# A change to a kernel

A Trainium2 kernel in raw Bass. Each change is traced through the code before it is run; then its result is given, and at the end why.

## The inputs

The reference program's inputs, by name, type and shape:

~~~text
L0_attn_x: float32 [2, 2048, 256]
L0_attn_w_qkv: float32 [256, 768]
L0_attn_w_out: float32 [256, 256]
L0_attn_b_out: float32 [256]
L0_ffn_in_proj_w: float32 [768, 256]
L0_ffn_in_proj_b: float32 [768]
L0_ffn_out_proj_w: float32 [256, 256]
L0_ffn_out_proj_b: float32 [256]
L0_ffn_gate_w: float32 [8, 256]
L0_ffn_gate_b: float32 [8]
L0_ffn_expert_w: float32 [8, 256, 256]
L0_ffn_expert_b: float32 [8, 256]
L0_ffn_ln1_w: float32 [256]
L0_ffn_ln1_b: float32 [256]
L0_ffn_ln2_w: float32 [256]
L0_ffn_ln2_b: float32 [256]
~~~

## The kernel

This version passes the check below. Parts that the changes do not touch are left out, as marked.

~~~python
from contextlib import ExitStack
import functools
import numpy as np
import concourse.bass as bass
from concourse import mybir
F32 = mybir.dt.float32
BF16 = mybir.dt.bfloat16
U32 = mybir.dt.uint32
ALU = mybir.AluOpType
ACT = mybir.ActivationFunctionType
AX_X = mybir.AxisListType.X
P = 128
E = 256
EC = E // P
B, N = 2, 2048
H, DH = 16, 16
DV = DH + 1
TB = N // P
NT = B * TB
GT = 4
GQ = GT * P
GB = TB // GT
NG = B * GB
HJ = 4
NE = 8
SLOTS = 6
KR = SLOTS * DH
NPART = 3
EPARTS = (0, 1, 2, 0, 1, 0)
STACKS = ((0, 0, 3, 0), (0, 3, 1, 0), (0, 4, 2, 0), (1, 0, 2, 0), (1, 2, 3, 0), (1, 5, 1, 0))
KRING = GB
QRING = 2
VRUN = 2
PB = VRUN * HJ
NEG = -1.0e30
EPS = 1e-5
LEAD = GT
TAIL = NT - GT
ORDER = (0, 1, 2, 3, 4, 5, 6, 7)
HALVED = (0, 7)
LATE = [GT * s + u for s in ORDER for u in range(GT)]
JOBS = [(s, hg, j0, GT // (1 + (s in HALVED))) for s in ORDER for j0 in ((0, GT // 2) if s in HALVED else (0,))
        for hg in range(H // HJ)]
NJ = len(JOBS)
def place(J):
    return ORDER.index(JOBS[J][0])
def first_diag(J):
    return GT * (JOBS[J][0] % GB)
def key_tiles(J):
    s, hg, j0, nj = JOBS[J]
    return first_diag(J) + j0 + nj
def key_tiles_before(J):
    return sum(key_tiles(x) for x in range(J))
def key_tile_at(g):
    J = 0
    while g >= key_tiles(J):
        g -= key_tiles(J)
        J += 1
    return J, g
def keys_groups(J):
    return JOBS[J][0] % GB + 1
def heads_together(cols):
    return HJ if cols == P else HJ // 2 if cols == 2 * P else 1
@functools.lru_cache(None)
def mx_list(J):
    s, hg, j0, nj = JOBS[J]
    out = []
    for c in range(keys_groups(J)):
        for j in range(j0, j0 + nj):
            cols = (j + 1) * P if c == s % GB else GQ
            n = heads_together(cols)
            out += [(c, j, h, n, cols) for h in range(0, HJ, n)]
    return out
def st_tiles(J, kb):
    s, hg, j0, nj = JOBS[J]
    return max(j0, kb - first_diag(J)), j0 + nj
@functools.lru_cache(None)
def st_list(J):
    out = []
    for kb in range(key_tiles(J)):
        lo, hi = st_tiles(J, kb)
        n = heads_together((hi - lo) * P)
        out += [(kb, h, n, (hi - lo) * P) for h in range(0, HJ, n)]
    return out
def st_last(J, kb):
    return max(i for i, x in enumerate(st_list(J)) if x[0] <= kb)
def tiles_before(J):
    return sum(x[3] for x in JOBS[:J])
def pair_count(pair):
    return sum(1 for x in range(pair % 4, pair + 1, 4) if x * 2 // GT != GB)
def loads_before(J, c):
    return sum(1 for x in range(J) if key_tiles(x) > GT * c)
def last_job(place_, u=GT - 1):
    return max((J for J in range(NJ) if place(J) == place_ and JOBS[J][2] <= u < JOBS[J][2] + JOBS[J][3]), default=-1)
def early_set(T):
    return T if T < LEAD else 0
def early_prior(T):
    return -1 if T < LEAD else 0 if T == LEAD else T - 1
def early_count(T):
    return 1 if T < LEAD else T - LEAD + 2
def late_set(T):
    return max(T - TAIL, 0)
def late_prior(T):
    return T - 1 if T <= TAIL else -1
def late_count(T):
    return T + 1 if T <= TAIL else 1
def dense_count(T):
    return T - SPARSE + 1 if T <= TAIL else 1
BANKS = 7
SHARE = {"mx": 3, "st": 3, "stage": 4}
EMPTIES = {"w_m": "w_mc", "w_o": "w_oc", "a_xT": "a_xTc", "a_q": "a_qc", "a_s": "a_exp", "a_pT": "a_pTc", "a_y": "a_yc", "a_o": "a_res", "r_rT": "r_rTc",
# ... lines 112 to 114 left out
EMPTIED_FOR = {reader: filler for filler, reader in EMPTIES.items()}
KBYTES = {"load_x": 256, "load_qk": 512, "load_out": 256, "load_in": 768, "load_b0": 128, "load_b1": 128, "load_b2": 640,
# ... lines 117 to 119 left out
INDIRECT = {"s_g": 2200, "b_g1": 2200, "b_g2": 2200, "t_sc": 2200}
SETTLE = {"PE": 200, "ACT": 150, "DVE": 150, "POOL": 120, "SP": 1700}
SPARSE = 24
CHUNK = 8
CHUNKS = SPARSE // CHUNK
BLOCKS = 2 * CHUNK + NE - 1
def stage_steps():
    rows = {}
    def add(name, T, engine, ns, *before):
        turn = {"a": -1.0, "d": 5.0, "f": 6.0, "g": 7.0, "w": -2.0}.get(name[0], 0.0) - (name[:4] == "load")
        if name[0] not in "dfg":
            turn -= 5
        rows[name, T] = engine, ns, T + turn + sum(x[0][0] == name[0] and x[1] == T for x in rows) / 32, \
            [x for x in before if x[1] >= 0]
# ... lines 134 to 138 left out
    add("w_eb", 0, "DVE", 1200, ("load_moe", 0))
# ... lines 140 to 154 left out
    for T in range(NT):
# ... lines 156 to 199 left out
    for T in range(NT):
# ... lines 201 to 235 left out
        if T < SPARSE:
# ... lines 237 to 247 left out
            add("b_load", T, "SP", 450, ("f_st", T), ("h_aff2", T - 1))
            add("b_g1", T, "POOL", 1300, ("t_tab", c), ("s_st", u + BLOCKS - 1), ("b_load", T))
            add("b_g2", T, "POOL", 1300, ("b_g1", T))
# ... lines 251 to 254 left out
            if i == CHUNK - 1:
# ... lines 256 to 262 left out
                for x in range(BLOCKS):
                    add("s_w", u + x, "SP", 900, ("t_tab", c), ("s_e", u + x - 2), ("w_o", 0))
                    add("s_g", u + x, "POOL", 1300, ("t_id", c), ("f_st", last), ("s_T", u + x - 2))
                    add("s_T", u + x, "PE", 215, ("s_g", u + x), ("s_e", u + x - 1))
                    add("s_Tc", u + x, "ACT", 300, ("s_T", u + x), ("s_e", u + x - 2))
                    add("s_e", u + x, "PE", 900, ("s_Tc", u + x), ("s_w", u + x))
                    add("s_ec", u + x, "ACT", 300, ("s_e", u + x), ("s_st", u + x - 2))
# ... lines 270 to 272 left out
            add("h_load", T, "SP", 450, ("b_g2", T), ("st0", tile), ("h_store", T - 1))
            add("h_st", T, "DVE", 330, ("b_g2", T))
# ... lines 275 to 317 left out
    def add(name, J, engine, ns, rank, *before):
        rows[name, J] = engine, ns, rank, [x for x in before if x[1] >= 0]
    for J in range(NJ):
        (s, hg, j0, nj), nk, length = JOBS[J], key_tiles(J), turn[J + 1] - turn[J]
# ... lines 322 to 326 left out
        for i, (c, j, h, heads, cols) in enumerate(mx_list(J)):
# ... lines 328 to 340 left out
        for i, (kb, h, heads, cols) in enumerate(st_list(J)):
# ... lines 342 to 361 left out
def kind_of(step):
    return step[0] if step[0] in SHARE else "stage"
# ... lines 364 to 371 left out
    for step, (_, _, _, before) in rows.items():
        before = set(before)
# ... lines 374 to 392 left out
        for engine, steps in open_steps.items() if best is None else ():
# ... lines 394 to 404 left out
        engine, ns, _, _ = rows[step]
# ... lines 406 to 428 left out
def build(nc, windows, cs, w_qk_t, w_out, in_t, in_b, wo_t, gate_t, exp_t, exp_b, rows, gate_b, out):
    order, use = plan()
    x0_dram = nc.dram_tensor("x0_scratch", (NT * P, E), F32, kind="Internal").ap()
    v_dram = nc.dram_tensor("v_scratch", (NT * P, H * DV), F32, kind="Internal").ap()
    acc_dram = nc.dram_tensor("acc_scratch", (SPARSE * P, E), F32, kind="Internal").ap()
    x1_dram = [nc.dram_tensor(f"x1{c}_scratch", (CHUNK * P, E), F32, kind="Internal").ap() for c in range(CHUNKS)]
    ys_dram = [nc.dram_tensor(f"ys{c}_scratch", (BLOCKS * P, E), F32, kind="Internal").ap() for c in range(CHUNKS)]
    id_dram = [nc.dram_tensor(f"id{c}_scratch", (BLOCKS * P, 2), U32, kind="Internal").ap() for c in range(CHUNKS)]
    parts_dram = nc.dram_tensor("parts_scratch", (NT * NPART * 2 * E, P), BF16, kind="Internal").ap()
    with ExitStack() as ctx:
        def sb(name, shape, dt=F32):
            return ctx.enter_context(nc.sbuf_tensor(name, shape, dt))
        def sem(name):
            return ctx.enter_context(nc.semaphore(name))
        small = sb("small", [P, 358])
        small_taken = 0
        def narrow(width):
            nonlocal small_taken
            small_taken += width
            return small[:, small_taken - width:small_taken]
        def four(width):
            return [narrow(width) for _ in range(4)]
# ... lines 451 to 466 left out
        b_out, b_v, b_op, g1, b1, g2, b2 = (rowv[:, i, :] for i in range(7))
        gathering = sb("gathering", [P, 4096])
        room_taken = 0
        def lodge(width):
            nonlocal room_taken
            room_taken += width
            return gathering[:, room_taken - width:room_taken]
        wslot = [lodge(EC * E).rearrange("p (c d) -> p c d", c=EC) for _ in range(2)]
        xslot, yslot = [lodge(E) for _ in range(2)], [lodge(E) for _ in range(2)]
# ... lines 476 to 480 left out
        before = hotR_before[:, CHUNK * 2 * NE:].rearrange("p (i e) -> p i e", i=CHUNK)
# ... lines 482 to 487 left out
        placed, own, ids = lodge(2 * CHUNK).bitcast(U32), lodge(4 * CHUNK).bitcast(U32), lodge(2 * BLOCKS).bitcast(U32)
        own = own.rearrange("p (i k o) -> p i k o", i=CHUNK, k=2)
        tab_w = lodge(BLOCKS).bitcast(mybir.dt.int32)
        accB, x0B, stB, mvB, rstdB, veB = lodge(E), lodge(E), lodge(6), lodge(2), lodge(1), lodge(1)
# ... lines 492 to 494 left out
        qs = sb("qs", [P, H * QRING * GQ], BF16)
        ks = sb("ks", [P, H * KRING * GQ], BF16)
        qs5 = qs[:, :].rearrange("p (r j h t) -> p r j h t", r=QRING, j=GT, h=H)
        ks5 = ks[:, :].rearrange("p (r j h t) -> p r j h t", r=KRING, j=GT, h=H)
# ... lines 499 to 504 left out
        nmp = sb("nmp", [P, P], BF16)
        nmT = sb("nmT", [NPART * GT * HJ, P], BF16)
# ... lines 507 to 512 left out
        def carve(name, width):
            nonlocal taken
            taken += width
            return [sb(name, [P, width])[:, :]] + [x[:, taken - width:taken] for x in early_room]
# ... lines 517 to 542 left out
        def halves(x):
            return x.rearrange("p (c t) -> p c t", c=EC)
# ... lines 545 to 561 left out
        eb = acc[0][0:NE, :]
# ... lines 563 to 570 left out
        bank = [ctx.enter_context(nc.psum_tensor(f"bank{i}", [P, 512], F32)) for i in range(8)]
        obank = bank[BANKS]
        def ps(*step):
            return bank[use[step][0]]
        filled = [sem(f"filled{b}") for b in range(BANKS)]
        emptied = [sem(f"emptied{b}") for b in range(BANKS)]
        def fill(*step):
            b, n = use[step]
            return filled[b], n
        def drain(*step):
            b, n = use[step]
            return emptied[b], n
        qk_loaded, out_loaded, in_loaded = sem("qk_loaded"), sem("out_loaded"), sem("in_loaded")
        b0_loaded, b1_loaded, b2_loaded = sem("b0_loaded"), sem("b1_loaded"), sem("b2_loaded")
        moe_loaded, ones_loaded, ones_rest = sem("moe_loaded"), sem("ones_loaded"), sem("ones_rest")
        consts, rows_set, scaled = sem("consts"), sem("rows_set"), sem("scaled")
        nm_ready, part0_ready, rest_ready, part1_ready, nmp_ready = (
            sem(x) for x in ("nm_ready", "part0_ready", "rest_ready", "part1_ready", "nmp_ready"))
        nm_loaded = sem("nm_loaded")
# ... lines 590 to 600 left out
        PAIR = 2 * 3 * 16
# ... lines 602 to 607 left out
        def split(T):
            return (first_parts_ready, T + 1) if T < LEAD else (parts_ready, T - LEAD + 1)
# ... lines 610 to 623 left out
        eb_loaded, eb_step, ebp_loaded = sem("eb_loaded"), sem("eb_step"), sem("ebp_loaded")
        wp_step = sem("wp_step")
        lists_ready, dummy_stored = sem("lists_ready"), sem("dummy_stored")
        hot_ready, hot12_ready, hotsum_ready, dg_ready = (
            sem(x) for x in ("hot_ready", "hot12_ready", "hotsum_ready", "dg_ready"))
        tab_step, x1_stored, ids_stored, ids_loaded = (
            sem(x) for x in ("tab_step", "x1_stored", "ids_stored", "ids_loaded"))
        acc_stored = sem("acc_stored")
        wslot_loaded, xslot_loaded, yslot_stored = (
            [sem(f"{x}{i}") for i in range(2)] for x in ("wslot_loaded", "xslot_loaded", "yslot_stored"))
        acc_loaded, gathered, hotR_step = (sem(x) for x in ("acc_loaded", "gathered", "hotR_step"))
        back_dve, back_pool, back_out = (sem(x) for x in ("back_dve", "back_pool", "back_out"))
        LISTS, TABS = 6, 12
        CONSTS, MOE_LOADS = 15, 5
        block = ctx.enter_context(nc.Block())
        @block.sync
        def _(sp):
            def x0_in_dram(T):
                return x0_stored[early_set(T)], 16 * early_count(T)
            for step in order:
# ... lines 644 to 670 left out
                elif name == "load_moe":
                    for dst, src in ((wo[:, :, :], wo_t.rearrange("(c p) d -> p c d", p=P)),
                                     (gw[:, :, :], gate_t.rearrange("(c p) d -> p c d", p=P)),
                                     (gb_sb[:, :], gate_b)):
                        sp.dma_start(dst, src).then_inc(moe_loaded, 16)
                    sp.dma_start(eb, exp_b).then_inc(eb_loaded, 16)
                elif name == "load_ebp":
                    sp.wait_ge(consts, CONSTS)
                    sp.wait_ge(eb_step, 4)
                    for i, a in enumerate(EPARTS):
                        sp.dma_start(ebp[i * NE:(i + 1) * NE, :], eparts[:, a * E:(a + 1) * E]).then_inc(ebp_loaded, 16)
                elif name == "load_ew":
                    sp.wait_ge(*fill("w_o", 0))
# ... lines 684 to 686 left out
                elif name == "load_dummy":
                    sp.wait_ge(lists_ready, LISTS)
                    for x in id_dram:
                        sp.dma_start(x.rearrange("(p t) o -> p (t o)", p=P), ids).then_inc(dummy_stored, 16)
                elif name == "f_st":
                    sp.wait_ge(*drain("f_b", T))
                    sp.wait_ge(x1_ready, T + 1)
                    sp.dma_start(x1_dram[T // CHUNK][T % CHUNK * P:(T % CHUNK + 1) * P, :], x1[0]).then_inc(x1_stored, 16)
                    sp.dma_start(acc_dram[T * P:(T + 1) * P, :], rD[0]).then_inc(acc_stored, 16)
                elif name == "t_id":
                    sp.wait_ge(ids_stored, 16 * 2 * CHUNK * (T + 1))
# ... lines 698 to 710 left out
                elif name == "s_st":
                    u, t = T, T % BLOCKS
                    sp.wait_ge(*drain("s_e", u))
                    sp.dma_start(ys_dram[u // BLOCKS][t * P:(t + 1) * P, :], yslot[u % 2]).then_inc(yslot_stored[u % 2], 16)
                elif name == "b_load":
                    sp.wait_ge(acc_stored, 16 * (T + 1))
                    if T:
                        sp.wait_ge(back_dve, 7 * (T - 1) + 4)
                    sp.dma_start(accB, acc_dram[T * P:(T + 1) * P, :]).then_inc(acc_loaded, 16)
# ... lines 720 to 723 left out
                elif name == "ones_later":
# ... lines 725 to 728 left out
                    sp.dma_start(ones[:, GT:, :], ones[:, 0:1, :].broadcast_to([NPART, (KRING - 1) * GT, H * P]))\
                        .then_inc(ones_rest, 16)
# ... lines 731 to 763 left out
                elif name[:3] == "qst":
# ... lines 765 to 772 left out
                    sp.dma_start(qs5[slot * DH:(slot + n) * DH, T // GT % QRING, T % GT],
# ... lines 774 to 792 left out
                elif name == "nm_st":
                    J = T
                    s, hg, j0, nj = JOBS[J]
                    sp.wait_ge(*drain("nm_T", J))
                    for j in range(nj):
                        sp.dma_start(qs5[KR:KR + NPART, place(J) % QRING, j0 + j, hg * HJ:(hg + 1) * HJ, :],
                                     nmT[j * NPART * HJ:(j + 1) * NPART * HJ, :]).then_inc(nm_loaded, 16)
# ... lines 800 to 815 left out
                elif name == "h_load":
                    tile = LATE[T]
                    sp.wait_ge(*x0_in_dram(tile))
                    sp.wait_ge(gathered, 32 * (T + 1))
                    if T:
                        sp.wait_ge(back_out, 16 * T)
                    sp.dma_start(x0B, x0_dram[tile * P:(tile + 1) * P, :]).then_inc(acc_loaded, 16)
                elif name == "h_store":
                    sp.wait_ge(back_dve, 7 * T + 7)
                    sp.dma_start(out[LATE[T] * P:(LATE[T] + 1) * P, :], x0B).then_inc(back_out, 16)
                elif name == "g_store":
# ... lines 827 to 833 left out
            sp.wait_ge(back_out, 16 * SPARSE)
        @block.gpsimd
        def _(pool):
# ... lines 837 to 853 left out
            for step in order:
# ... lines 855 to 928 left out
                elif name == "t_sc":
                    pool.wait_ge(tab_step, TABS * (T + 1))
                    pool.wait_ge(dummy_stored, 16 * CHUNKS)
# ... lines 932 to 934 left out
                elif name == "s_g":
                    u, t = T, T % BLOCKS
                    pool.wait_ge(ids_loaded, 16 * (u // BLOCKS + 1))
                    pool.wait_ge(x1_stored, 16 * CHUNK * (u // BLOCKS + 1))
                    if u >= 2:
                        pool.wait_ge(*fill("s_T", u - 2))
                    pool.indirect_dma_start(xslot[u % 2], None, x1_dram[u // BLOCKS], bass.IndirectOffsetOnAxis(
                        ap=ids[:, 2 * t:2 * t + 1], axis=0)).then_inc(xslot_loaded[u % 2], 16)
                elif name in ("b_g1", "b_g2"):
                    k = int(name[3]) - 1
                    u = (T // CHUNK + 1) * BLOCKS - 1
                    if k == 0:
                        pool.wait_ge(tab_step, TABS * (T // CHUNK + 1))
                        pool.wait_ge(acc_loaded, 32 * T + 16)
                        for x in (u - 1, u):
                            pool.wait_ge(yslot_stored[x % 2], 16 * (x // 2 + 1))
                    else:
                        pool.wait_ge(gathered, 32 * T + 16)
                    pool.indirect_dma_start(accB, None, ys_dram[T // CHUNK], bass.IndirectOffsetOnAxis(
                        ap=placed[:, 2 * (T % CHUNK) + k:2 * (T % CHUNK) + k + 1], axis=0), compute_op=ALU.add)\
                        .then_inc(gathered, 16)
                elif name == "h_rstd2":
                    pool.wait_ge(back_dve, 7 * T + 2)
                    if T:
                        pool.wait_ge(back_pool, 5 * T)
# ... lines 960 to 962 left out
                elif name == "h_xb":
                    if T == 0:
                        pool.wait_ge(b2_loaded, 16)
                    pool.wait_ge(acc_loaded, 32 * T + 32)
                    pool.wait_ge(back_pool, 5 * T + 2)
                    pool.tensor_tensor(x0B, x0B, b2, ALU.add).then_inc(back_pool, 1)
                elif name == "h_rstd3":
                    pool.wait_ge(back_dve, 7 * T + 6)
                    pool.wait_ge(back_pool, 5 * T + 3)
                    pool.tensor_scalar(veB, mvB[:, 1:2], EPS, None, ALU.add).then_inc(back_pool, 1)
# ... lines 973 to 1006 left out
        def _(act):
            def copy(o, i, scale=1.0):
                return nc.scalar.activation(o, i, ACT.Copy, scale=scale)
            for step in order:
# ... lines 1011 to 1034 left out
                elif name == "nm_Tc":
                    J = T
                    act.wait_ge(*fill("nm_T", J))
                    if J:
                        act.wait_ge(nm_loaded, 16 * tiles_before(J))
# ... lines 1040 to 1042 left out
                elif name == "o_evac":
                    J = T
# ... lines 1045 to 1095 left out
                elif name == "s_ec":
                    u = T
                    act.wait_ge(*fill("s_e", u))
                    if u >= 2:
                        act.wait_ge(yslot_stored[u % 2], 16 * (u // 2))
                    t = u % BLOCKS
                    act.wait_ge(ids_loaded, 16 * (u // BLOCKS + 1))
                    copy(yslot[u % 2], bk[:, 0:E], ids[:, 2 * t + 1:2 * t + 2].bitcast(F32)).then_inc(emptied[b], 1)
                elif name in ("f_e1c", "f_e3c"):
                    k = int(name[3])
# ... lines 1106 to 1113 left out
        def _(dve):
            v = nc.vector
            for step in order:
# ... lines 1117 to 1141 left out
                elif name in ("nm_b", "nm_c", "nm_d", "nm_e"):
                    nj = JOBS[T][3]
                    whole, rest = (x[:, 0:nj * HJ].rearrange("p (j h) -> p j h", j=nj) for x in (nm, nmd))
                    part = [nmp[:, 0:nj * NPART * HJ].rearrange("p (j a h) -> p j a h", j=nj, a=NPART)[:, :, a, :]
# ... lines 1146 to 1326 left out
                    def spread(x, n):
                        return x.unsqueeze(1).broadcast_to([P, n, NE])
# ... lines 1329 to 1344 left out
                elif name == "w_eb":
                    part = [eparts[:, a * E:(a + 1) * E] for a in range(NPART)]
                    dve.wait_ge(eb_loaded, 16)
                    v.tensor_copy(part[0], eb).then_inc(eb_step, 1)
                    dve.wait_ge(eb_step, 1)
                    v.tensor_tensor(eb, eb, part[0], ALU.subtract).then_inc(eb_step, 1)
                    dve.wait_ge(eb_step, 2)
                    v.tensor_copy(part[1], eb).then_inc(eb_step, 1)
                    dve.wait_ge(eb_step, 3)
                    v.tensor_tensor(part[2], eb, part[1], ALU.subtract).then_inc(eb_step, 1)
# ... lines 1355 to 1396 left out
                elif name == "f_gt":
                    dve.wait_ge(top_ready, T + 1)
                    if T == 0:
                        dve.wait_ge(lists_ready, LISTS)
                    elif T % CHUNK == 0:
                        dve.wait_ge(ids_stored, 16 * 2 * T)
                    v.tensor_copy(own[:, T % CHUNK, :, 1].bitcast(F32), top8[:, 0:2]).then_inc(dg_ready, 1)
                elif name == "t_tab":
# ... lines 1405 to 1411 left out
                    if T:
                        dve.wait_ge(gathered, 32 * CHUNK * T)
                        dve.wait_ge(tab_step, n0)
                    v.tensor_scalar(tab_c, bk[:, 0:NE], 1.0 / P, None, ALU.mult).then_inc(emptied[b], 1)
                    dve.wait_ge(*drain("t_cnt", T))
                    v.tensor_tensor(G, tab_c.unsqueeze(2).broadcast_to(by_e), iota8.unsqueeze(1).broadcast_to(by_e),
# ... lines 1418 to 1445 left out
                elif name in ("f_e0c", "f_e2c"):
# ... lines 1447 to 1452 left out
                    v.scalar_tensor_tensor(out=acc[f], in0=bk[:, E:2 * E], scalar=wts[f][:, 2 * k + 1:2 * k + 2],
                                           in1=acc[f], op0=ALU.mult, op1=ALU.add).then_inc(emptied[b], 1)
                elif name == "h_st":
                    dve.wait_ge(gathered, 32 * (T + 1))
                    if T:
                        dve.wait_ge(back_dve, 7 * T)
                    v.bn_stats(stB, accB).then_inc(back_dve, 1)
                elif name == "h_mv":
                    dve.wait_ge(back_dve, 7 * T + 1)
                    v.bn_aggr(mvB, stB).then_inc(back_dve, 1)
                elif name == "h_norm2":
                    dve.wait_ge(back_dve, 7 * T + 2)
                    v.scalar_tensor_tensor(out=accB, in0=accB, scalar=mvB[:, 0:1], in1=g2, op0=ALU.subtract,
                                           op1=ALU.mult).then_inc(back_dve, 1)
                elif name == "h_aff2":
                    dve.wait_ge(back_dve, 7 * T + 3)
                    dve.wait_ge(back_pool, 5 * T + 3)
                    v.scalar_tensor_tensor(out=x0B, in0=accB, scalar=rstdB[:, 0:1], in1=x0B, op0=ALU.mult,
                                           op1=ALU.add).then_inc(back_dve, 1)
                elif name == "h_zst":
                    dve.wait_ge(back_dve, 7 * T + 4)
                    v.bn_stats(stB, x0B).then_inc(back_dve, 1)
                elif name == "h_zmv":
                    dve.wait_ge(back_dve, 7 * T + 5)
                    v.bn_aggr(mvB, stB).then_inc(back_dve, 1)
                elif name == "h_norm3":
                    dve.wait_ge(back_pool, 5 * T + 5)
                    v.tensor_scalar(x0B, x0B, mvB[:, 0:1], rstdB[:, 0:1], ALU.subtract, ALU.mult)\
                        .then_inc(back_dve, 1)
                elif name == "g_y":
                    dve.wait_ge(esum_ready, T - SPARSE + 1)
# ... lines 1484 to 1517 left out
        def _(pe):
# ... lines 1519 to 1521 left out
            for step in order:
# ... lines 1523 to 1529 left out
                if name == "mx":
# ... lines 1531 to 1548 left out
                    for x in range(heads):
                        head = hg * HJ + h + x
                        last = mm(bk[:, x * cols:(x + 1) * cols].rearrange("p (n t) -> p n t", t=P),
                                  qs5[0:KR, pos % QRING, j, head, :], ks5[0:KR, kslot, 0:cols // P, head, :],
# ... lines 1553 to 1560 left out
                elif name == "st":
# ... lines 1562 to 1566 left out
                    if J == i == 0:
                        pe.wait_ge(ones_loaded, 16)
                    if i == 0 and place(J) == 1 and hg == 0:
                        pe.wait_ge(ones_rest, 16)
                    if i == 0:
                        pe.wait_ge(nm_loaded, 16 * tiles_before(J + 1))
# ... lines 1573 to 1576 left out
                    for x in range(heads):
                        head = hg * HJ + h + x
                        last = mm(bk[:, x * cols:(x + 1) * cols].rearrange("p (n t) -> p n t", t=P),
                                  ks5[0:KR + NPART, kslot, kb % GT, head, :],
                                  qs5[0:KR + NPART, place(J) % QRING, lo:hi, head, :],
# ... lines 1582 to 1739 left out
def kernel(L0_attn_x, L0_attn_w_qkv, L0_attn_w_out, L0_attn_b_out, L0_ffn_in_proj_w, L0_ffn_in_proj_b,
# ... lines 1741 to 1775 left out
    args = [nc.dram_tensor(n, a.shape, mybir.dt.from_np(a.dtype), kind="ExternalInput").ap()
            for n, a in arrays.items()]
    args.append(nc.dram_tensor("out", (NT * P, E), F32, kind="ExternalOutput").ap())
# ... lines 1779 to 1782 left out
~~~

## The check

Each version is built for the chip and then run in the instruction-level simulator with its race detector on. The run must end, and the outputs must be finite and agree with the reference within bounds. A version can fail by a data race, a semaphore race, a deadlock, NaN or inf, wrong values, a read of memory that it has not written, or a refusal by the build. The simulator fills memory that was never written with NaN and refuses most reads of bytes that still belong to an earlier tile.

## Change 1, to the kernel above

~~~diff
--- before.py
+++ after.py
@@ -84,8 +84,6 @@
     return out
 def st_last(J, kb):
     return max(i for i, x in enumerate(st_list(J)) if x[0] <= kb)
-def tiles_before(J):
-    return sum(x[3] for x in JOBS[:J])
 def pair_count(pair):
     return sum(1 for x in range(pair % 4, pair + 1, 4) if x * 2 // GT != GB)
 def loads_before(J, c):
@@ -117,7 +115,7 @@
           "load_moe": 300, "load_ew": 2048, "st0": 128, "vstore": 136, "pst": 384, "d_load": 128, "g_load": 128,
           "g_store": 128, "f_st": 256, "t_id": 100, "s_w": 256, "s_st": 128, "b_load": 128, **{f"{'qk'[x[0]]}st{k % 3}": 64 * x[2] for k, x in enumerate(STACKS)},
           **{f"kh{hg}{k}": 16 * STACKS[3 + k][2] for k in range(3) for hg in range(H // HJ)}, **{f"vload{c}": 136 for c in range(GB)}}
-INDIRECT = {"s_g": 2200, "b_g1": 2200, "b_g2": 2200, "t_sc": 2200}
+INDIRECT = {"s_g": 3600, "b_g1": 4000, "b_g2": 5000, "t_sc": 3600}
 SETTLE = {"PE": 200, "ACT": 150, "DVE": 150, "POOL": 120, "SP": 1700}
 SPARSE = 24
 CHUNK = 8
@@ -136,7 +134,7 @@
         add(name, 0, "SP", 1600 if name == "load_moe" else 500,
             *[("kst2", GT - 1)] * (name in late_loads), *[("w_o", 0)] * (name == "load_ew"))
         rows[name, 0] = *rows[name, 0][:2], -6.99 + k / 8, rows[name, 0][3]
-    add("w_eb", 0, "DVE", 1200, ("load_moe", 0))
+    add("w_eb", 0, "DVE", 1200, ("load_moe", 0), ("load_ew", 0), ("w_scale", 0))
     add("load_ebp", 0, "SP", 2700, ("w_eb", 0))
     rows["w_eb", 0] = *rows["w_eb", 0][:2], -0.5, rows["w_eb", 0][3]
     rows["load_ebp", 0] = *rows["load_ebp", 0][:2], -0.5, rows["load_ebp", 0][3]
@@ -245,9 +243,9 @@
             add("f_st", T, "SP", 900, ("f_acc0", T))
             i = T % CHUNK
             last = c * CHUNK + CHUNK - 1
-            add("b_load", T, "SP", 450, ("f_st", T), ("h_aff2", T - 1))
-            add("b_g1", T, "POOL", 1300, ("t_tab", c), ("s_st", u + BLOCKS - 1), ("b_load", T))
-            add("b_g2", T, "POOL", 1300, ("b_g1", T))
+            add("b_load", T, "SP", 450, ("f_st", T), ("h_aff2", T - 2), ("s_st", u + BLOCKS - 1))
+            add("b_g1", T, "POOL", 1900, ("t_tab", c), ("s_st", u + BLOCKS - 1), ("b_load", T))
+            add("b_g2", T, "POOL", 1900, ("b_g1", T))
             back = c * CHUNK + CHUNK - 1 + 6 + 1.2 + (2.6 + 0.5 * i if c < CHUNKS - 1 else 1.3 + 0.25 * i)
             rows["b_load", T] = *rows["b_load", T][:2], back - 0.3, rows["b_load", T][3]
             rows["b_g1", T] = *rows["b_g1", T][:2], back - 0.2, rows["b_g1", T][3]
@@ -263,15 +261,15 @@
                 for x in range(BLOCKS):
                     add("s_w", u + x, "SP", 900, ("t_tab", c), ("s_e", u + x - 2), ("w_o", 0))
                     add("s_g", u + x, "POOL", 1300, ("t_id", c), ("f_st", last), ("s_T", u + x - 2))
-                    add("s_T", u + x, "PE", 215, ("s_g", u + x), ("s_e", u + x - 1))
+                    add("s_T", u + x, "PE", 215, ("s_g", u + x), ("s_Tc", u + x - 1))
                     add("s_Tc", u + x, "ACT", 300, ("s_T", u + x), ("s_e", u + x - 2))
                     add("s_e", u + x, "PE", 900, ("s_Tc", u + x), ("s_w", u + x))
-                    add("s_ec", u + x, "ACT", 300, ("s_e", u + x), ("s_st", u + x - 2))
+                    add("s_ec", u + x, "ACT", 300, ("s_e", u + x), ("s_st", u + x - 2), *[("h_store", c * CHUNK - 1)] * (x < 2))
                     add("s_st", u + x, "SP", 900, ("s_ec", u + x))
                     for k, name in enumerate(("s_w", "s_g", "s_T", "s_Tc", "s_e", "s_ec", "s_st")):
                         rows[name, u + x] = *rows[name, u + x][:2], base + 0.1 + (2.5 if c < CHUNKS - 1 else 1.2) * x / BLOCKS + k / 100, rows[name, u + x][3]
-            add("h_load", T, "SP", 450, ("b_g2", T), ("st0", tile), ("h_store", T - 1))
-            add("h_st", T, "DVE", 330, ("b_g2", T))
+            add("h_load", T, "SP", 450, ("st0", tile), ("h_store", T - 2), ("s_st", u + BLOCKS - 1))
+            add("h_st", T, "DVE", 330, ("b_g2", T), ("h_norm3", T - 1))
             add("h_mv", T, "DVE", 100, ("h_st", T))
             add("h_rstd2", T, "POOL", 950, ("h_mv", T))
             add("h_xb", T, "POOL", 700, ("h_load", T), ("h_rstd2", T))
@@ -488,13 +486,14 @@
         placed, own, ids = lodge(2 * CHUNK).bitcast(U32), lodge(4 * CHUNK).bitcast(U32), lodge(2 * BLOCKS).bitcast(U32)
         own = own.rearrange("p (i k o) -> p i k o", i=CHUNK, k=2)
         tab_w = lodge(BLOCKS).bitcast(mybir.dt.int32)
-        accB, x0B, stB, mvB, rstdB, veB = lodge(E), lodge(E), lodge(6), lodge(2), lodge(1), lodge(1)
+        accB, x0B = [lodge(E), yslot[0]], [lodge(E), yslot[1]]
+        stB, mvB, rstdB, veB = lodge(6), lodge(2), lodge(1), lodge(1)
         assert room_taken <= 4096
         wqkt = ew[:, 0, 0:2 * EC * E].rearrange("p (c d) -> p c d", c=2 * EC)
         woutn = ew[:, 1, 0:EC * E].rearrange("p (c d) -> p c d", c=EC)
         qs = sb("qs", [P, H * QRING * GQ], BF16)
         ks = sb("ks", [P, H * KRING * GQ], BF16)
-        qs5 = qs[:, :].rearrange("p (r j h t) -> p r j h t", r=QRING, j=GT, h=H)
+        qs6 = qs[:, :].rearrange("p (r g j h t) -> p r g j h t", r=QRING, g=H // HJ, j=GT, h=HJ)
         ks5 = ks[:, :].rearrange("p (r j h t) -> p r j h t", r=KRING, j=GT, h=H)
         ones = ks[KR:KR + NPART, :].rearrange("p (n c) -> p n c", n=KRING * GT)
         vcur = sb("vcur", [P, TB, HJ, DV])
@@ -582,7 +581,7 @@
             return emptied[b], n
         qk_loaded, out_loaded, in_loaded = sem("qk_loaded"), sem("out_loaded"), sem("in_loaded")
         b0_loaded, b1_loaded, b2_loaded = sem("b0_loaded"), sem("b1_loaded"), sem("b2_loaded")
-        moe_loaded, ones_loaded, ones_rest = sem("moe_loaded"), sem("ones_loaded"), sem("ones_rest")
+        moe_loaded, ones_loaded = sem("moe_loaded"), sem("ones_loaded")
         consts, rows_set, scaled = sem("consts"), sem("rows_set"), sem("scaled")
         nm_ready, part0_ready, rest_ready, part1_ready, nmp_ready = (
             sem(x) for x in ("nm_ready", "part0_ready", "rest_ready", "part1_ready", "nmp_ready"))
@@ -621,9 +620,9 @@
             sem(x) for x in ("x0fb_ready", "y_ready", "st2_ready", "mv2_ready", "ve2_ready", "rstd2_ready"))
         xh2_ready, z_ready, st3_ready, mv3_ready, ve3_ready, rstd3_ready, ob_ready = (
             sem(x) for x in ("xh2_ready", "z_ready", "st3_ready", "mv3_ready", "ve3_ready", "rstd3_ready", "ob_ready"))
-        eb_loaded, eb_step, ebp_loaded = sem("eb_loaded"), sem("eb_step"), sem("ebp_loaded")
+        ebp_loaded = sem("ebp_loaded")
         wp_step = sem("wp_step")
-        lists_ready, dummy_stored = sem("lists_ready"), sem("dummy_stored")
+        lists_ready = sem("lists_ready")
         hot_ready, hot12_ready, hotsum_ready, dg_ready = (
             sem(x) for x in ("hot_ready", "hot12_ready", "hotsum_ready", "dg_ready"))
         tab_step, x1_stored, ids_stored, ids_loaded = (
@@ -631,11 +630,17 @@
         acc_stored = sem("acc_stored")
         wslot_loaded, xslot_loaded, yslot_stored = (
             [sem(f"{x}{i}") for i in range(2)] for x in ("wslot_loaded", "xslot_loaded", "yslot_stored"))
-        acc_loaded, gathered, hotR_step = (sem(x) for x in ("acc_loaded", "gathered", "hotR_step"))
-        back_dve, back_pool, back_out = (sem(x) for x in ("back_dve", "back_pool", "back_out"))
+        hotR_step = sem("hotR_step")
+        acc_loaded, residual_loaded, gathered, back_out = (
+            [sem(f"{x}{i}") for i in range(2)] for x in ("acc_loaded", "residual_loaded", "gathered", "back_out"))
+        back_dve, back_pool = sem("back_dve"), sem("back_pool")
         LISTS, TABS = 6, 12
-        CONSTS, MOE_LOADS = 15, 5
+        CONSTS, MOE_LOADS = 15, 6
         block = ctx.enter_context(nc.Block())
+        def blocks_stored(engine, T):
+            last = (T // CHUNK + 1) * BLOCKS - 1
+            for x in (last - 1, last):
+                engine.wait_ge(yslot_stored[x % 2], 16 * (x // 2 + 1))
         @block.sync
         def _(sp):
             def x0_in_dram(T):
@@ -673,10 +678,10 @@
                                      (gw[:, :, :], gate_t.rearrange("(c p) d -> p c d", p=P)),
                                      (gb_sb[:, :], gate_b)):
                         sp.dma_start(dst, src).then_inc(moe_loaded, 16)
-                    sp.dma_start(eb, exp_b).then_inc(eb_loaded, 16)
+                    sp.dma_start(eb, exp_b).then_inc(moe_loaded, 16)
                 elif name == "load_ebp":
                     sp.wait_ge(consts, CONSTS)
-                    sp.wait_ge(eb_step, 4)
+                    sp.wait_ge(scaled, 2 + 4)
                     for i, a in enumerate(EPARTS):
                         sp.dma_start(ebp[i * NE:(i + 1) * NE, :], eparts[:, a * E:(a + 1) * E]).then_inc(ebp_loaded, 16)
                 elif name == "load_ew":
@@ -687,7 +692,7 @@
                 elif name == "load_dummy":
                     sp.wait_ge(lists_ready, LISTS)
                     for x in id_dram:
-                        sp.dma_start(x.rearrange("(p t) o -> p (t o)", p=P), ids).then_inc(dummy_stored, 16)
+                        sp.dma_start(x.rearrange("(p t) o -> p (t o)", p=P), ids).then_inc(ids_loaded, 16)
                 elif name == "f_st":
                     sp.wait_ge(*drain("f_b", T))
                     sp.wait_ge(x1_ready, T + 1)
@@ -714,9 +719,10 @@
                     sp.dma_start(ys_dram[u // BLOCKS][t * P:(t + 1) * P, :], yslot[u % 2]).then_inc(yslot_stored[u % 2], 16)
                 elif name == "b_load":
                     sp.wait_ge(acc_stored, 16 * (T + 1))
-                    if T:
-                        sp.wait_ge(back_dve, 7 * (T - 1) + 4)
-                    sp.dma_start(accB, acc_dram[T * P:(T + 1) * P, :]).then_inc(acc_loaded, 16)
+                    if T >= 2:
+                        sp.wait_ge(back_dve, 7 * (T - 2) + 4)
+                    blocks_stored(sp, T)
+                    sp.dma_start(accB[T % 2], acc_dram[T * P:(T + 1) * P, :]).then_inc(acc_loaded[T % 2], 16)
                 elif name == "ones":
                     sp.wait_ge(rows_set, 2)
                     sp.dma_start(ones[:, 1:GT, :], ones[:, 0:1, :].broadcast_to([NPART, GT - 1, H * P]))\
@@ -726,8 +732,9 @@
                         sp.wait_ge(*drain("r_v", x))
                         for stored in (x0_stored, parts_stored, v_stored):
                             sp.wait_ge(stored[x], 16)
+                    sp.wait_ge(ones_loaded, 16)
                     sp.dma_start(ones[:, GT:, :], ones[:, 0:1, :].broadcast_to([NPART, (KRING - 1) * GT, H * P]))\
-                        .then_inc(ones_rest, 16)
+                        .then_inc(ones_loaded, 16)
                 elif name == "st0":
                     sp.wait_ge(x0_ready, T + 1)
                     sp.dma_start(x0_dram[T * P:(T + 1) * P, :], x0[e]).then_inc(x0_stored[e], 16)
@@ -770,7 +777,7 @@
                     if pair >= 4:
                         sp.wait_ge(q_loaded[pair % 4], PAIR * (pair // 4))
                     r0 = tile * (NPART * 2 * E) + a * E
-                    sp.dma_start(qs5[slot * DH:(slot + n) * DH, T // GT % QRING, T % GT],
+                    sp.dma_start(qs6[slot * DH:(slot + n) * DH, T // GT % QRING, :, T % GT],
                                  parts_dram[r0:r0 + n * E, :].rearrange("(d h) t -> d h t", h=H))\
                         .then_inc(q_loaded[pair % 4], 16)
                 elif name[:5] == "vload":
@@ -794,9 +801,8 @@
                     J = T
                     s, hg, j0, nj = JOBS[J]
                     sp.wait_ge(*drain("nm_T", J))
-                    for j in range(nj):
-                        sp.dma_start(qs5[KR:KR + NPART, place(J) % QRING, j0 + j, hg * HJ:(hg + 1) * HJ, :],
-                                     nmT[j * NPART * HJ:(j + 1) * NPART * HJ, :]).then_inc(nm_loaded, 16)
+                    sp.dma_start(qs6[KR:KR + NPART, place(J) % QRING, hg, j0:j0 + nj].rearrange("a j h t -> a (j h t)"),
+                                 nmT[0:nj * NPART * HJ, :]).then_inc(nm_loaded, 16)
                 elif name in ("d_load", "g_load"):
                     tile = LATE[T]
                     sp.wait_ge(*x0_in_dram(tile))
@@ -816,13 +822,13 @@
                 elif name == "h_load":
                     tile = LATE[T]
                     sp.wait_ge(*x0_in_dram(tile))
-                    sp.wait_ge(gathered, 32 * (T + 1))
-                    if T:
-                        sp.wait_ge(back_out, 16 * T)
-                    sp.dma_start(x0B, x0_dram[tile * P:(tile + 1) * P, :]).then_inc(acc_loaded, 16)
+                    if T >= 2:
+                        sp.wait_ge(back_out[T % 2], 16 * (T // 2))
+                    blocks_stored(sp, T)
+                    sp.dma_start(x0B[T % 2], x0_dram[tile * P:(tile + 1) * P, :]).then_inc(residual_loaded[T % 2], 16)
                 elif name == "h_store":
                     sp.wait_ge(back_dve, 7 * T + 7)
-                    sp.dma_start(out[LATE[T] * P:(LATE[T] + 1) * P, :], x0B).then_inc(back_out, 16)
+                    sp.dma_start(out[LATE[T] * P:(LATE[T] + 1) * P, :], x0B[T % 2]).then_inc(back_out[T % 2], 16)
                 elif name == "g_store":
                     sp.wait_ge(ob_ready, T - SPARSE + 1)
                     sp.dma_start(out[LATE[T] * P:(LATE[T] + 1) * P, :], x0f[f]).then_inc(out_stored[f], 16)
@@ -831,7 +837,8 @@
                     sp.wait_ge(done[early_set(x)], 16 * early_count(x))
             for T in range(TAIL, NT):
                 sp.wait_ge(out_stored[late_set(T)], 16 * dense_count(T))
-            sp.wait_ge(back_out, 16 * SPARSE)
+            for x in range(2):
+                sp.wait_ge(back_out[x], 16 * (SPARSE // 2))
         @block.gpsimd
         def _(pool):
             pool.memset(idf[:, :], 0.0).then_inc(consts, 1)
@@ -928,13 +935,14 @@
                     pool.memset(ids, 0).then_inc(lists_ready, 1)
                 elif name == "t_sc":
                     pool.wait_ge(tab_step, TABS * (T + 1))
-                    pool.wait_ge(dummy_stored, 16 * CHUNKS)
+                    if T == 0:
+                        pool.wait_ge(ids_loaded, 16 * CHUNKS)
                     for x in range(2 * CHUNK):
                         pool.indirect_dma_start(id_dram[T], bass.IndirectOffsetOnAxis(ap=placed[:, x:x + 1], axis=0),
                                                 own[:, x // 2, x % 2, :], None).then_inc(ids_stored, 16)
                 elif name == "s_g":
                     u, t = T, T % BLOCKS
-                    pool.wait_ge(ids_loaded, 16 * (u // BLOCKS + 1))
+                    pool.wait_ge(ids_loaded, 16 * (CHUNKS + u // BLOCKS + 1))
                     pool.wait_ge(x1_stored, 16 * CHUNK * (u // BLOCKS + 1))
                     if u >= 2:
                         pool.wait_ge(*fill("s_T", u - 2))
@@ -942,17 +950,15 @@
                         ap=ids[:, 2 * t:2 * t + 1], axis=0)).then_inc(xslot_loaded[u % 2], 16)
                 elif name in ("b_g1", "b_g2"):
                     k = int(name[3]) - 1
-                    u = (T // CHUNK + 1) * BLOCKS - 1
                     if k == 0:
                         pool.wait_ge(tab_step, TABS * (T // CHUNK + 1))
-                        pool.wait_ge(acc_loaded, 32 * T + 16)
-                        for x in (u - 1, u):
-                            pool.wait_ge(yslot_stored[x % 2], 16 * (x // 2 + 1))
+                        pool.wait_ge(acc_loaded[T % 2], 16 * (T // 2 + 1))
+                        blocks_stored(pool, T)
                     else:
-                        pool.wait_ge(gathered, 32 * T + 16)
-                    pool.indirect_dma_start(accB, None, ys_dram[T // CHUNK], bass.IndirectOffsetOnAxis(
+                        pool.wait_ge(gathered[T % 2], 32 * (T // 2) + 16)
+                    pool.indirect_dma_start(accB[T % 2], None, ys_dram[T // CHUNK], bass.IndirectOffsetOnAxis(
                         ap=placed[:, 2 * (T % CHUNK) + k:2 * (T % CHUNK) + k + 1], axis=0), compute_op=ALU.add)\
-                        .then_inc(gathered, 16)
+                        .then_inc(gathered[T % 2], 16)
                 elif name == "h_rstd2":
                     pool.wait_ge(back_dve, 7 * T + 2)
                     if T:
@@ -963,9 +969,9 @@
                 elif name == "h_xb":
                     if T == 0:
                         pool.wait_ge(b2_loaded, 16)
-                    pool.wait_ge(acc_loaded, 32 * T + 32)
+                    pool.wait_ge(residual_loaded[T % 2], 16 * (T // 2 + 1))
                     pool.wait_ge(back_pool, 5 * T + 2)
-                    pool.tensor_tensor(x0B, x0B, b2, ALU.add).then_inc(back_pool, 1)
+                    pool.tensor_tensor(x0B[T % 2], x0B[T % 2], b2, ALU.add).then_inc(back_pool, 1)
                 elif name == "h_rstd3":
                     pool.wait_ge(back_dve, 7 * T + 6)
                     pool.wait_ge(back_pool, 5 * T + 3)
@@ -1036,7 +1042,7 @@
                     J = T
                     act.wait_ge(*fill("nm_T", J))
                     if J:
-                        act.wait_ge(nm_loaded, 16 * tiles_before(J))
+                        act.wait_ge(nm_loaded, 16 * J)
                     nj = JOBS[J][3]
                     rows_nm = NPART * nj * HJ
                     copy(nmT[0:rows_nm, :], bk[0:rows_nm, 0:P // 2].bitcast(BF16)).then_inc(emptied[b], 1)
@@ -1098,8 +1104,10 @@
                     act.wait_ge(*fill("s_e", u))
                     if u >= 2:
                         act.wait_ge(yslot_stored[u % 2], 16 * (u // 2))
+                    if u >= BLOCKS and u % BLOCKS < 2:
+                        act.wait_ge(back_out[1], 16 * (u // BLOCKS * CHUNK // 2))
                     t = u % BLOCKS
-                    act.wait_ge(ids_loaded, 16 * (u // BLOCKS + 1))
+                    act.wait_ge(ids_loaded, 16 * (CHUNKS + u // BLOCKS + 1))
                     copy(yslot[u % 2], bk[:, 0:E], ids[:, 2 * t + 1:2 * t + 2].bitcast(F32)).then_inc(emptied[b], 1)
                 elif name in ("f_e1c", "f_e3c"):
                     k = int(name[3])
@@ -1142,7 +1150,7 @@
                 elif name in ("nm_b", "nm_c", "nm_d", "nm_e"):
                     nj = JOBS[T][3]
                     whole, rest = (x[:, 0:nj * HJ].rearrange("p (j h) -> p j h", j=nj) for x in (nm, nmd))
-                    part = [nmp[:, 0:nj * NPART * HJ].rearrange("p (j a h) -> p j a h", j=nj, a=NPART)[:, :, a, :]
+                    part = [nmp[:, 0:nj * NPART * HJ].rearrange("p (a j h) -> p a j h", j=nj, a=NPART)[:, a]
                             for a in range(NPART)]
                     if name == "nm_b":
                         if T == 0:
@@ -1344,14 +1352,14 @@
                         v.tensor_tensor(slots[:, 5, :], wrest, slots[:, 3, :], ALU.subtract).then_inc(wp_step, 1)
                 elif name == "w_eb":
                     part = [eparts[:, a * E:(a + 1) * E] for a in range(NPART)]
-                    dve.wait_ge(eb_loaded, 16)
-                    v.tensor_copy(part[0], eb).then_inc(eb_step, 1)
-                    dve.wait_ge(eb_step, 1)
-                    v.tensor_tensor(eb, eb, part[0], ALU.subtract).then_inc(eb_step, 1)
-                    dve.wait_ge(eb_step, 2)
-                    v.tensor_copy(part[1], eb).then_inc(eb_step, 1)
-                    dve.wait_ge(eb_step, 3)
-                    v.tensor_tensor(part[2], eb, part[1], ALU.subtract).then_inc(eb_step, 1)
+                    dve.wait_ge(moe_loaded, 16 * MOE_LOADS)
+                    v.tensor_copy(part[0], eb).then_inc(scaled, 1)
+                    dve.wait_ge(scaled, 2 + 1)
+                    v.tensor_tensor(eb, eb, part[0], ALU.subtract).then_inc(scaled, 1)
+                    dve.wait_ge(scaled, 2 + 2)
+                    v.tensor_copy(part[1], eb).then_inc(scaled, 1)
+                    dve.wait_ge(scaled, 2 + 3)
+                    v.tensor_tensor(part[2], eb, part[1], ALU.subtract).then_inc(scaled, 1)
                 elif name == "f_acc0":
                     dve.wait_ge(*fill("f_b", T))
                     dve.wait_ge(x1_ready, T + 1)
@@ -1410,7 +1418,8 @@
                     for x in range(CHUNK):
                         dve.wait_ge(*drain("f_rk", T * CHUNK + x))
                     if T:
-                        dve.wait_ge(gathered, 32 * CHUNK * T)
+                        for x in range(2):
+                            dve.wait_ge(gathered[x], 16 * CHUNK * T)
                         dve.wait_ge(tab_step, n0)
                     v.tensor_scalar(tab_c, bk[:, 0:NE], 1.0 / P, None, ALU.mult).then_inc(emptied[b], 1)
                     dve.wait_ge(*drain("t_cnt", T))
@@ -1453,31 +1462,31 @@
                     v.scalar_tensor_tensor(out=acc[f], in0=bk[:, E:2 * E], scalar=wts[f][:, 2 * k + 1:2 * k + 2],
                                            in1=acc[f], op0=ALU.mult, op1=ALU.add).then_inc(emptied[b], 1)
                 elif name == "h_st":
-                    dve.wait_ge(gathered, 32 * (T + 1))
+                    dve.wait_ge(gathered[T % 2], 32 * (T // 2 + 1))
                     if T:
                         dve.wait_ge(back_dve, 7 * T)
-                    v.bn_stats(stB, accB).then_inc(back_dve, 1)
+                    v.bn_stats(stB, accB[T % 2]).then_inc(back_dve, 1)
                 elif name == "h_mv":
                     dve.wait_ge(back_dve, 7 * T + 1)
                     v.bn_aggr(mvB, stB).then_inc(back_dve, 1)
                 elif name == "h_norm2":
                     dve.wait_ge(back_dve, 7 * T + 2)
-                    v.scalar_tensor_tensor(out=accB, in0=accB, scalar=mvB[:, 0:1], in1=g2, op0=ALU.subtract,
+                    v.scalar_tensor_tensor(out=accB[T % 2], in0=accB[T % 2], scalar=mvB[:, 0:1], in1=g2, op0=ALU.subtract,
                                            op1=ALU.mult).then_inc(back_dve, 1)
                 elif name == "h_aff2":
                     dve.wait_ge(back_dve, 7 * T + 3)
                     dve.wait_ge(back_pool, 5 * T + 3)
-                    v.scalar_tensor_tensor(out=x0B, in0=accB, scalar=rstdB[:, 0:1], in1=x0B, op0=ALU.mult,
+                    v.scalar_tensor_tensor(out=x0B[T % 2], in0=accB[T % 2], scalar=rstdB[:, 0:1], in1=x0B[T % 2], op0=ALU.mult,
                                            op1=ALU.add).then_inc(back_dve, 1)
                 elif name == "h_zst":
                     dve.wait_ge(back_dve, 7 * T + 4)
-                    v.bn_stats(stB, x0B).then_inc(back_dve, 1)
+                    v.bn_stats(stB, x0B[T % 2]).then_inc(back_dve, 1)
                 elif name == "h_zmv":
                     dve.wait_ge(back_dve, 7 * T + 5)
                     v.bn_aggr(mvB, stB).then_inc(back_dve, 1)
                 elif name == "h_norm3":
                     dve.wait_ge(back_pool, 5 * T + 5)
-                    v.tensor_scalar(x0B, x0B, mvB[:, 0:1], rstdB[:, 0:1], ALU.subtract, ALU.mult)\
+                    v.tensor_scalar(x0B[T % 2], x0B[T % 2], mvB[:, 0:1], rstdB[:, 0:1], ALU.subtract, ALU.mult)\
                         .then_inc(back_dve, 1)
                 elif name == "g_y":
                     dve.wait_ge(esum_ready, T - SPARSE + 1)
@@ -1549,7 +1558,7 @@
                     for x in range(heads):
                         head = hg * HJ + h + x
                         last = mm(bk[:, x * cols:(x + 1) * cols].rearrange("p (n t) -> p n t", t=P),
-                                  qs5[0:KR, pos % QRING, j, head, :], ks5[0:KR, kslot, 0:cols // P, head, :],
+                                  qs6[0:KR, pos % QRING, head // HJ, j, head % HJ, :], ks5[0:KR, kslot, 0:cols // P, head, :],
                                   start=heads < HJ, stop=x == HJ - 1 or not diag)
                         if diag and heads < HJ:
                             last = mm(bk[:, x * cols + j * P:x * cols + (j + 1) * P], idb[:, :], maskb[:, :],
@@ -1567,9 +1576,9 @@
                     if J == i == 0:
                         pe.wait_ge(ones_loaded, 16)
                     if i == 0 and place(J) == 1 and hg == 0:
-                        pe.wait_ge(ones_rest, 16)
+                        pe.wait_ge(ones_loaded, 32)
                     if i == 0:
-                        pe.wait_ge(nm_loaded, 16 * tiles_before(J + 1))
+                        pe.wait_ge(nm_loaded, 16 * (J + 1))
                     kslot = ((s // GB) * GB + kb // GT) % KRING
                     if heads == HJ:
                         mm(bk[:, :].rearrange("p (h t) -> p h t", h=HJ), maskb[:, :],
@@ -1578,7 +1587,7 @@
                         head = hg * HJ + h + x
                         last = mm(bk[:, x * cols:(x + 1) * cols].rearrange("p (n t) -> p n t", t=P),
                                   ks5[0:KR + NPART, kslot, kb % GT, head, :],
-                                  qs5[0:KR + NPART, place(J) % QRING, lo:hi, head, :],
+                                  qs6[0:KR + NPART, place(J) % QRING, head // HJ, lo:hi, head % HJ, :],
                                   start=heads < HJ, stop=x == HJ - 1 or not diag)
                         if diag and heads < HJ:
                             last = mm(bk[:, x * cols:x * cols + P], maskb[:, :], idb[:, :], start=False, stop=True)
~~~

### Trace

1. Hunks in order.
 - `tiles_before` is removed; `INDIRECT` costs rise.
 - Planner rows change for `w_eb`, `b_load`, `b_g1`, `b_g2`, `s_T`, `s_ec`, `h_load` and `h_st`.
 - `accB` and `x0B` become pairs; the second members are `yslot[0]` and `yslot[1]`. `qs5` becomes `qs6`, with the head group outside the tile.
 - `ones_rest`, `eb_loaded`, `eb_step` and `dummy_stored` merge into `ones_loaded`, `moe_loaded`, `scaled` and `ids_loaded`; `MOE_LOADS` becomes 6.
 - `acc_loaded`, `gathered` and `back_out` become pairs; `residual_loaded` is new; `blocks_stored` is a helper.
 - `nm_st` becomes one DMA; `nmp` columns go from (j a h) to (a j h); `nm_loaded` counts jobs.
 - `s_ec` gains a wait on `back_out[1]`; `t_tab` waits on both `gathered`; the back steps index by `T % 2`; `mx` and `st` read `qs6`.

2. Space. Two lodges of E replace two lodges of E, so `room_taken` is unchanged. Semaphores: four names go, three become eight, net +1. A NeuronCore has 256, of which some are reserved, according to the Trainium skill's pages; the printed lines do not give the total, so nothing follows from that.

3. Does `accB[1]` (= `yslot[0]`) overwrite a block still being stored? `b_load` at T=1 calls `blocks_stored`: last = 22, so x=21 gives `yslot_stored[1]` >= 16*11 and x=22 gives `yslot_stored[0]` >= 16*12. Odd u up to 21 number 11, even u up to 22 number 12: exact. T=9: last = 45, x=44 and x=45 both give 16*23, again exact. T=23: last = 68, x=67 gives 16*34 and x=68 gives 16*35; odd u to 67 are 34, even to 68 are 35. Each slot has one store in flight, because `s_ec` waits `16 * (u // 2)`. `h_load` has the same call, so `x0B[1]` (= `yslot[1]`) is covered too.

4. The opposite direction: can chunk 1's `s_ec` write `yslot` while tile 7 still uses it? u=23 waits `back_out[1] >= 16 * (1 * 8 // 2)` = 64, the stores of T=1, 3, 5, 7. u=46 waits 128. The store of T=7 follows `h_norm3`, which follows `h_aff2`, the last reader of `accB[1]`. u=24 writes `yslot[0]` and has the same wait; later u follow on ACT's FIFO queue. `back_out[1]` cannot be past 64 with T=7 unstored, since tile 9 itself needs chunk 1's blocks. That direction is ordered.

5. Counts within a parity. `b_load` T waits `back_dve` 7*(T-2)+4, the increment of `h_aff2` T-2. T=2 needs 4, T=23 needs 151. Hence a second load on `acc_loaded[T%2]` cannot be in flight with the first. `b_g1` waits 16*(T//2+1): T=0 16, T=3 32, T=23 192. `b_g2` waits 32*(T//2)+16, so the two accumulates are serialised, as the Trainium skill's DMA page requires for accumulating DMAs on the same bytes. `h_st` waits 32*(T//2+1). Each sum is met by that parity's increments alone.

6. `t_tab` waits `gathered[x] >= 16 * CHUNK * T`: T=1 gives 128 = four tiles of 32 per parity; T=2 gives 256 = eight. So `placed` is rewritten only after all the gathers that read it.

7. `h_load` T=2 waits `back_out[0] >= 16`, T=23 waits `back_out[1] >= 176`, eleven odd stores. It no longer waits for `gathered`; does anything miss that? `h_xb` waits `residual_loaded[T%2]` 16*(T//2+1), and `x0B` is a different buffer from `accB`. `h_aff2` waits for `h_norm2` and for `back_pool` 5*T+3. The final waits are 16*12 per parity for 24 tiles. `stB`, `mvB` and `rstdB` stay single, and `h_st` still waits `back_dve` 7*T, past the previous `h_norm3`. Nothing is left open there.

8. `ids_loaded`: three dummies raise it to 48. `t_sc` at T=0 waits 48; the `t_id` load comes after `ids_stored`, which only `t_sc` raises. So 48 can be met only by the dummies. `s_g` and `s_ec` wait 16*(3+1) = 64 for chunk 0 and 96 for chunk 2. Dropping the wait at T>0 is closed by Pool's own earlier wait.

9. `moe_loaded`: three loads and `eb` make four. The old constant 5 implies two in `load_ew` (partly left out), giving 6. `w_eb` waits 96; its predecessors `load_moe`, `load_ew` cover that. `load_ew` waits `fill("w_o", 0)`, a step with its own predecessors that does not need `w_eb` in any printed line. No cycle shows.

10. `scaled`: `w_eb` adds four after `w_scale`'s two (the code of `w_scale` is left out; `2 + 1` implies two). Could the first copy's increment satisfy a wait meant for `w_scale`? The copy is issued only after `load_ew`, hence after `w_o` filled its bank, and the planner puts `w_scale` first. `load_ebp` waits 6. The hidden consumers cannot be examined further.

11. `ones_loaded`: `ones_later` now waits 16 before issuing, so 16 means the first DMA and 32 both. PE waits 16 and 32 accordingly. The planner rows of `ones` and `ones_later` are left out; the first needs only `rows_set`, the second stored tiles.

12. Layout of `qs6`: within a slot and group g, j stride is 512, h stride 128, so (j h t) is contiguous for `j0:j0+nj`. For nj=4 the destination is [3, 2048] and the source [48, 128], 6144 elements each; for nj=2, [3, 1024] and [24, 128], 3072 each. Row order of `nmT` is a, j, h because `nmp` is now (a j h); the destination walks a, j, h, t. They agree. The old transfer also had a [3, 4, 128] destination against [12, 128]. Partition stays in dim 0.

13. `qst`: destination [n*16, 4, 4, 128], source [n*16, 16, 128]; head = 4*g + h, matching `head // HJ`, `head % HJ` in `mx` and `st`. The `lo:hi` slice keeps shape [99, n, 128]. With j inside g, does a tile's load touch another tile's bytes while a halved job reads? Different j are disjoint 512-element pieces, so no.

14. `nm_loaded`: `nm_Tc` J waits 16*J, so one transfer is in flight; `st` waits 16*(J+1). Printed users of `tiles_before` and of the dropped names are all replaced.

15. Deadlock by planned order. `b_load` lists `h_aff2` T-2 and the last `s_st`; `h_load` lists `h_store` T-2; `s_ec` lists `h_store` c*8-1, which drops out for c=0. Chunk 1's block 0 waits on chunk 0's back pass, which needs only chunk 0's blocks. `s_T` now follows `s_Tc` u-1 rather than `s_e` u-1; `s_Tc` still follows `s_e` u-2. `t_tab`'s row and the body of `plan` are left out, so its order cannot be confirmed further.

16. No fault follows from the printed lines. The riskiest new access is the reuse of `yslot` as back-pass buffers; `blocks_stored` closes it one way and `act.wait_ge(back_out[1], ...)` the other. What remains is hidden: the plan's order, the semaphore total and where `eparts` lies. The forecast is a pass.

Verdict before the run: it passes the check (chance of passing: 77 in 100).

### Result

The version passed the check. It also gave the right result on a Trainium2 chip.

## Why change 1 passed

A near version failed with a semaphore race:

~~~text
SemaphoreRace: DVE (I-10101) waits for semaphore $120 moe_loaded >= 80, which can be met by SP (I-177) (incremented it to 16), SP (I-178) (incremented it to 32), SP (I-179) (incremented it to 48), SP (I-180) (incremented it to 64), SP (I-183) (incremented it to 80) and also by SP (I-178) (incremented it to 32), SP (I-179) (incremented it to 48), SP (I-180) (incremented it to 64), SP (I-183) (incremented it to 80), SP (I-184) (incremented it to 96): on hardware the wait may pass after either.
~~~

From that version to this one (the hunks that bear on the fault; 6 others are left out):

~~~diff
--- before.py
+++ after.py
@@ -636,5 +636,5 @@
         back_dve, back_pool = sem("back_dve"), sem("back_pool")
         LISTS, TABS = 6, 12
-        CONSTS, MOE_LOADS = 15, 5
+        CONSTS, MOE_LOADS = 15, 6
         block = ctx.enter_context(nc.Block())
         def blocks_stored(engine, T):
~~~

The near version broke at `moe_loaded`. `eb` used to count on its own `eb_loaded`; now `sp.dma_start(eb, exp_b).then_inc(moe_loaded, 16)` adds a sixth transfer to a semaphore that carried five. `CONSTS, MOE_LOADS = 15, 6` makes `dve.wait_ge(moe_loaded, 16 * MOE_LOADS)` wait for 96, the sum of all six, so no subset can satisfy it.

The near version left 5. Its message shows 80 met by I-177, I-178, I-179, I-180, I-183, or by I-178, I-179, I-180, I-183, I-184: one load may still be in flight. I-177 to I-180 are likely the four of `load_moe`, I-183 and I-184 the two of `load_ew`; DVE I-10101 is likely the wait in `w_eb`. The six other hunks between the two versions are not printed, and the message names only `moe_loaded`.

The deciding rule, that a wait must not be satisfiable with an increment it did not count, unless that increment is ordered after the wait or after the increments it counted, is the check's and the message's. The Trainium skill's DMA page supports it: transfers finish independently, and a count short of the full sum does not tell which bytes landed. In the kernel before the change, 5 was the full count because `eb` had its own semaphore.

The `yslot` reuse is ordered by `blocks_stored` and `act.wait_ge(back_out[1], ...)`; this version passed on the chip too.

The trace in hindsight. The forecast was right. Step 9 decided the near version's hazard: three loads plus `eb` make four, the old 5 implies two in `load_ew`, so 6 and a wait of 96. The message's six SP increments confirm that count. Steps 3 and 4 close the `yslot` reuse both ways, and steps 5 to 8 recount correctly.



Steps 9, 10 and 15 rested on left-out lines: the body of `load_ew`, `w_scale`'s two increments, the `t_tab` row and `plan`. The pass settles that the build accepts the semaphore total and the differently grouped `qst` shapes, and that the planned order does not deadlock.

To carry over. When a DMA's completion is moved onto a semaphore shared with other DMAs in flight, recount every increment and check that the wait asks for the full sum of all but those ordered after the wait or after the increments it counts, since DMAs on one queue need not complete in issue order.
